# A change to a kernel

A Trainium2 kernel in raw Bass. Each change is traced through the code before it is run; then its result is given, and at the end why.

## The inputs

The reference program's inputs, by name, type and shape:

~~~text
x: float32 [128, 64, 128]
ctx_1024: float32 [128, 64, 128]
L0_attn_Wq: float32 [128, 128]
L0_attn_Wk: float32 [128, 128]
L0_attn_Wv: float32 [128, 128]
L0_attn_Wo: float32 [128, 128]
L0_attn_bo: float32 [128]
L0_ffn_gate: float32 [128, 8]
L0_ffn_experts_w1: float32 [8, 128, 512]
L0_ffn_experts_w2: float32 [8, 512, 128]
L0_ffn_experts_w3: float32 [8, 128, 512]
~~~

## The kernel

This version passes the check below. Parts that the changes do not touch are left out, as marked.

~~~python
from contextlib import ExitStack
import numpy as np
import concourse.bass as bass
from concourse import mybir
from concourse.alu_op_type import AluOpType as ALU
ACT = mybir.ActivationFunctionType
AX = mybir.AxisListType
F32 = mybir.dt.float32
F16 = mybir.dt.float16
BF16 = mybir.dt.bfloat16
I32 = mybir.dt.int32
U32 = mybir.dt.uint32
P = 128
S = 64
NH = 16
HD = 8
UNROLL = 4
RING = 4
TILE = 2 * P
ROW = P + 2
EPS = 1e-5
X_SCALE = 2.0 ** 8
W_SCALE = 2.0 ** 14
H_BOUND = 2.0 ** 15
TINY = 1e-15
def constants(n_tok, n_exp):
# ... lines 27 to 39 left out
    parts = {
# ... lines 41 to 49 left out
        "iota_e": np.broadcast_to(np.arange(n_exp), (P, n_exp)),
        "base_e": np.broadcast_to(np.arange(n_exp) * (n_tok + TILE), (P, n_exp)),
        "spare_ids": 2 * n_tok + p[:, None] + P * np.arange(4 * n_exp)[None, :],
        "ids": 2 * p[:, None] + 2 * P * (np.arange(2 * n_tok // P) // 2) + np.arange(2 * n_tok // P) % 2,
        "tile_no": np.broadcast_to(np.arange(2 * n_tok // TILE + n_exp), (P, 2 * n_tok // TILE + n_exp)),
    }
    where, at = {}, 0
# ... lines 57 to 63 left out
    def __init__(self, eng, i, snaps, off):
        self.eng, self.i, self.snaps, self.off = eng, i, snaps, off
    def slot(self, n):
        return self.off % n
    def number(self, lo=0, hi=None):
        return self.off if self.i is None else self.i * UNROLL + self.off
    def count(self, back=0):
        n = self.off + 1 - back
        if self.i is None:
            return n
        assert n > 0
        key = (UNROLL, n)
        if key not in self.snaps:
            self.snaps[key] = self.eng.snap(self.i * UNROLL + n)
        return self.snaps[key]
    def ring_count(self, per, back=0):
        n = (self.off - back) // RING + 1
        if self.i is None:
            return per * n
        assert n > 0
        key = (per, n)
        if key not in self.snaps:
            self.snaps[key] = self.eng.snap((self.i + n) * per)
        return self.snaps[key]
def wait(item, sem, back=0):
    if item.i is None and item.off + 1 - back <= 0:
        return
    item.eng.wait_ge(sem, item.count(back))
def wait_ring(item, sems, back=0, per=16):
    if item.i is None and item.off - back < 0:
        return
    item.eng.wait_ge(sems[(item.off - back) % RING], item.ring_count(per, back))
def run_steps(eng, n, first, lags, body):
    def alone(s):
        body(lambda lag: Item(eng, None, None, s - lag) if 0 <= s - lag < n else None)
    for s in range(first):
        alone(s)
    if n > first:
        with eng.Fori(0, (n - first) // UNROLL) as i:
            snaps = {}
            for k in range(UNROLL):
                body(lambda lag, k=k: Item(eng, i, snaps, first + k - lag))
    for s in range(n, n + lags):
        alone(s)
def build(nc, x, ctx, w_qkv, wo_by_token, bo, gate, w1, w3, w2, table, where, out):
    n_tok = x.shape[0]
    n_exp, inner = w1.shape[0], w1.shape[2]
    n_chunk = inner // P
    n_duo = n_tok // (2 * P)
    region = n_tok + TILE
    n_tiles = 2 * n_tok // TILE + n_exp
    A_FIRST, A_LAGS = 12, 8
    B_FIRST, B_LAGS = 8, 3
    C_SLICES = 4
    n_chunks_c = n_tok // P // C_SLICES
    C_FIRST, C_LAGS = 8, 2
    assert (n_duo - A_FIRST) % UNROLL == 0 and (n_tiles - B_FIRST) % UNROLL == 0
    xs = nc.dram_tensor("routed_rows", [n_exp * (region + TILE), ROW], F32).ap()
    halves = nc.dram_tensor("token_halves", [2 * n_tok + 2 * n_exp * TILE, P], F32).ap()
# ... lines 123 to 126 left out
    with ExitStack() as stack:
        def sb(name, shape, dt=F32):
            return stack.enter_context(nc.sbuf_tensor(name, [P, *shape], dt))
        def ps(name, n):
            return stack.enter_context(nc.psum_tensor(name, [P, n], F32))
        def sem(name):
            return stack.enter_context(nc.semaphore(name))
        def ring_sem(name):
            return [sem(f"{name}{i}") for i in range(RING)]
        tab = sb("tab", [table.shape[1]])
        def const(name):
            a, b = where[name]
            return tab[:, a:b]
# ... lines 140 to 160 left out
        prod_ev = sb("prod_ev", [2, NH, HD, NH])
# ... lines 162 to 190 left out
        def zero_rows(ap):
            return ap[:, 0:2 * n_exp * ROW].rearrange("p (n c) -> p n c", c=ROW)
        spare_rows = zero_rows(prod_ev[:, :, :, :, :].rearrange("p u i d j -> p (u i d j)"))
        pad_rows = zero_rows(w_new)
        def in_new(at, c):
            return w_new[:, at * RING * 2:(at + c) * RING * 2].rearrange("p (r u c) -> p r u c", r=RING, u=2)
        xg, yw, xh = in_new(0, ROW), in_new(ROW, P), in_new(ROW + P, P)
        x_hl = sb("x_hl", [2, 2, TILE], F16)
        wt = sb("wt", [RING, 2])
        stage_b = prod_qk[:, :, :, :].rearrange("p u d i -> p (u d i)")
# ... lines 201 to 207 left out
        fstat, fmv = sb("fstat", [2, C_SLICES, 6]), sb("fmv", [2, C_SLICES, 2])
        fve, frs = sb("fve", [2, C_SLICES]), sb("frs", [2, C_SLICES])
        XT, SC, YY, TR = ps("XT", 512), ps("SC", 512), ps("YY", 512), ps("TR", 512)
        QKV, KV = ps("QKV", 1024), ps("KV", 1024)
        qkv_ps = QKV[:, :].rearrange("p (u c) -> p u c", u=2)[:, :, 0:3 * P]
        YT, Y = YY[:, 0:2 * P], YY[:, 2 * P:4 * P]
        X2T, LG, RANK = TR[:, 0:2 * P], TR[:, 256:256 + 2 * n_exp], XT[:, 256:256 + 3 * n_exp]
        tab_in, small_in = sem("tab_in"), sem("small_in")
        abs_ready = sem("abs_ready")
        w_in = [sem(f"w_in{n}") for n in range(3)]
        max_ready, mats_ready, max_spread, top_ready, top_kept, inv_ready, scale_ready, hi_ready, lo_ready, exp_scales = (
            sem(n) for n in ("max_ready", "mats_ready", "max_spread", "top_ready", "top_kept", "inv_ready", "scale_ready",
                             "hi_ready", "lo_ready", "exp_scales"))
        consts_ready, pool_consts = sem("consts_ready"), sem("pool_consts")
        xt_done, qkv_done, x2t_done, logit_done, yt_done, y_done, rank_done = (
            sem(n) for n in ("xt_done", "qkv_done", "x2t_done", "logit_done", "yt_done", "y_done",
                             "rank_done"))
        score_done = [sem(f"score_done{u}") for u in range(2)]
        oraw_ready = [sem(f"oraw_ready{u}") for u in range(2)]
        sub_done = sem("sub_done")
        kv_done = [sem(f"kv_done{n}") for n in range(4)]
        xt_ready, qkv_ready, e_ready, og_ready, yt_ready, x2t_ready, ex_ready = (
            sem(n) for n in ("xt_ready", "qkv_ready", "e_ready", "og_ready", "yt_ready", "x2t_ready", "ex_ready"))
        qk_ready = [sem(f"qk_ready{u}") for u in range(2)]
        kvp_ready = [sem(f"kvp_ready{n}") for n in range(4)]
        m_ready, den_ready, rden_ready, on_ready = (
            sem(n) for n in ("m_ready", "den_ready", "rden_ready", "on_ready"))
        lg_ready, mx_ready, ix_ready, oh_ready, ohs_ready, dlt_ready = (
            sem(n) for n in ("lg_ready", "mx_ready", "ix_ready", "oh_ready", "ohs_ready", "dlt_ready"))
        res2_ready, stat2_ready, mv2_ready, res1_ready, stat1_ready, mv1_ready, ret_ready = (
            sem(n) for n in ("res2_ready", "stat2_ready", "mv2_ready", "res1_ready", "stat1_ready", "mv1_ready",
                             "ret_ready"))
        nb_ready, x1_ready, x2_ready, dn_ready, w1_ready, w2_ready = (
            sem(n) for n in ("nb_ready", "x1_ready", "x2_ready", "dn_ready", "w1_ready", "w2_ready"))
        xqa_ready, xqb_ready, xq_ready = (sem(n) for n in ("xqa_ready", "xqb_ready", "xq_ready"))
        posf_ready, cnt_ready, posw_ready, pos_ready = (
            sem(n) for n in ("posf_ready", "cnt_ready", "posw_ready", "pos_ready"))
        xka_ready, xkb_ready, xk_ready, kv_ready, id_ready = (
            sem(n) for n in ("xka_ready", "xkb_ready", "xk_ready", "kv_ready", "id_ready"))
        ev_ready = [sem(f"ev_ready{u}") for u in range(2)]
        ve_ready, rs_ready = sem("ve_ready"), sem("rs_ready")
        x_in, x_res_in, ctx_in, routed_out = (ring_sem(n) for n in ("x_in", "x_res_in", "ctx_in", "routed_out"))
        chain, padi_ready, table_ready, pads_out = sem("chain"), sem("padi_ready"), sem("table_ready"), sem("pads_out")
        spare_ready, spare_out, pads_ready = sem("spare_ready"), sem("spare_out"), sem("pads_ready")
        xg_in, half_out = ring_sem("xg_in"), ring_sem("half_out")
        xgt_done, down_done = sem("xgt_done"), sem("down_done")
        g_done, u_done, sil_ready, hid_ready = (
            [sem(f"{n}{half}") for half in range(2)] for n in ("g_done", "u_done", "sil_ready", "hid_ready"))
        xhi_ready, xlo_ready, xh_ready, hhi_ready, hlo_ready = (
            sem(n) for n in ("xhi_ready", "xlo_ready", "xh_ready", "hhi_ready", "hlo_ready"))
        yw_ready, tok_ready, wt_ready = (sem(n) for n in ("yw_ready", "tok_ready", "wt_ready"))
        fin_in, fin_out = ring_sem("fin_in"), ring_sem("fin_out")
        fsum_ready, fstat_ready, fmv_ready, fve_ready, frs_ready, fout_ready = (
            sem(n) for n in ("fsum_ready", "fstat_ready", "fmv_ready", "fve_ready", "frs_ready", "fout_ready"))
        marks = sb("marks", [6])
        marked = [sem(f"marked{n}") for n in range(6)]
        def stand(it, n):
            wait(it, marked[n], 1)
            if n < 4:
                it.eng.memset(marks[:, n:n + 1], 0.0).then_inc(marked[n], 1)
            else:
                it.eng.tensor_tensor(marks[:, n:n + 1], half_c[:, 0:1], half_c[:, 0:1], ALU.add).then_inc(marked[n], 1)
        def absolute(n):
            return (w1_hl, w3_hl, w2_hl)[n][:, :, :].rearrange("p k i -> p (k i)").bitcast(F32)
        def moments_slot(it, lag):
            return (it.off + lag) % 2
        def wait_norms(c, d, sem, back=0):
            if c:
                wait(c, sem, back)
            else:
                wait(d, sem, back - 1)
        def at_step(at, n):
            it = at(0)
            return it is not None and it.i is None and it.off == n
        MEASURE, SPREAD_MAX, SPLIT, FETCH = (2, 6, 9), (3, 7, 10), (4, 8, 11), (5, 9)
        SPREAD = QKV[:, 3 * P:4 * P]
        def swapped(ap):
            return couples(ap)[:, :, ::-1]
        def couples(ap):
            return ap.rearrange("p (e w) -> p e w", w=2)
        def twice(ap):
            return ap.unsqueeze(1).to_broadcast([P, 2, ap.shape[1]])
        block = stack.enter_context(nc.Block())
        @block.sync
        def _(eng):
            eng.dma_start(tab[:, :], table).then_inc(tab_in, 16)
            eng.dma_start(w_qkv_sb[:, :], w_qkv).then_inc(small_in, 16)
            eng.dma_start(wo_sb[:, :, :], wo_by_token).then_inc(small_in, 16)
            eng.dma_start(bo_sb[:, :], bo).then_inc(small_in, 16)
            eng.dma_start(gate_sb[:, :], gate).then_inc(small_in, 16)
            eng.wait_ge(spare_ready, 1)
            eng.dma_start(xs[n_exp * region:n_exp * (region + TILE), :].rearrange("(n p) c -> p n c", p=P),
                          spare_rows).then_inc(spare_out, 16)
            def step(at):
                if it := at(0):
                    wait(it, xt_done, RING)
                    eng.dma_start(x_sb[:, it.slot(RING), :, :], x_duos[it.number()]).then_inc(x_in[it.slot(RING)], 16)
                if it := at(3):
                    wait(it, y_done, RING)
                    eng.dma_start(x_res[:, it.slot(RING), :, :], x_duos[it.number()]).then_inc(x_res_in[it.slot(RING)], 16)
                    wait(it, kv_ready, RING)
                    wait(it, xkb_ready, RING)
                    eng.dma_start(ctx_sb[:, it.slot(RING), :, :], ctx_duos[it.number()]).then_inc(ctx_in[it.slot(RING)], 16)
            run_steps(eng, n_duo, A_FIRST, A_LAGS, step)
            eng.wait_ge(pads_ready, 1)
            eng.wait_ge(padi_ready, 1)
            for n in range(n_exp // 2):
                row = eng.value_load(pad_i[0:1, n:n + 1], min_val=n * region, max_val=n * region + n_tok)
                eng.dma_start(xs[bass.ds(row, TILE), :].rearrange("(u p) c -> p u c", p=P),
                              pad_rows[:, 2 * n:2 * n + 2, :]).then_inc(pads_out, 16)
            for r in range(RING):
                eng.wait_ge(routed_out[r], 64 * n_duo // RING)
            eng.wait_ge(pads_out, 16 * n_exp)
            eng.wait_ge(spare_out, 16)
            eng.wait_ge(lo_ready, 3)
            eng.wait_ge(table_ready, 1)
            def load_tile(at):
                if t := at(0):
                    row = eng.value_load(tile_base[0:1, bass.ds(t.number(), 1)], min_val=0, max_val=(n_exp - 1) * TILE + n_exp * region)
                    wait(t, xgt_done, RING)
                    wait(t, xh_ready, RING)
                    wait(t, wt_ready, RING)
                    wait(t, tok_ready, RING)
                    eng.dma_start(xg[:, t.slot(RING), :, :],
                                  xs[bass.ds(row, TILE), :].rearrange("(u p) c -> p u c", p=P)).then_inc(xg_in[t.slot(RING)], 16)
            run_steps(eng, n_tiles, B_FIRST, 0, load_tile)
            for r in range(RING):
                eng.wait_ge(half_out[r], 32 * n_tiles // RING)
            def last_norm(at):
                if c := at(0):
                    wait(c, fout_ready, RING)
                    eng.dma_start(fin[:, c.slot(RING), :, :, :],
                                  half_rows[:, bass.ds(c.number() * C_SLICES, C_SLICES), :, :]).then_inc(fin_in[c.slot(RING)], 16)
            run_steps(eng, n_chunks_c, C_FIRST, 0, last_norm)
        @block.tensor
        def _(eng):
            eng.wait_ge(tab_in, 16)
            eng.wait_ge(small_in, 16 * 4)
            eng.wait_ge(consts_ready, 1)
            def step(at):
                z, a, m, y, c, d, e = (at(lag) for lag in (1, 2, 3, 5, 6, 7, 8))
                def kv_sums(n):
                    if n < 2:
                        wait(c, kvp_ready[n + 2], 1)
                    else:
                        wait(c, kvp_ready[n - 2])
                    eng.matmul(KV[:, 512 * (n % 2):512 * (n % 2) + 512], tri,
                               kv[:, c.slot(2), n // 2, 512 * (n % 2):512 * (n % 2) + 512],
                               start=True, stop=True).then_inc(kv_done[n], 1)
                def scores(it, u):
                    wait(it, qk_ready[u])
                    wait(it, e_ready, 1)
                    for n in range(HD):
                        mm = eng.matmul(SC[:, 256 * u:256 * u + 256], ident, prod_qk[:, u, n, :],
                                        start=(n == 0 and u == 0), stop=(n == HD - 1), skip_group_check=True)
                    mm.then_inc(score_done[u], 1)
                if m:
                    scores(m, 1)
                if c:
                    wait(c, kv_ready)
                    kv_sums(0)
                    kv_sums(1)
                if z:
                    wait_ring(z, x_in)
                    wait(z, xt_ready, 1)
                    wait(z, posf_ready, 8)
                    wait(z, cnt_ready, 8)
                    for u in range(2):
                        mm = eng.transpose(XT[:, P * u:P * u + P], x_sb[:, z.slot(RING), u, :], ident)
                    mm.then_inc(xt_done, 1)
                if m:
                    wait(m, m_ready)
                    eng.matmul(SC[:, :].rearrange("p (i j) -> p i j", j=NH), minus,
                               m_sb[:, :, :].rearrange("p u i -> p (u i)").unsqueeze(2).to_broadcast([P, 2 * NH, NH]),
                               start=False, stop=True, skip_group_check=True).then_inc(sub_done, 1)
                if y:
                    wait(y, og_ready)
                    wait(y, res1_ready, 1)
                    for n in range(HD):
                        mm = eng.matmul(YT, wo_sb[:, n, :], o_g[:, :, n, :, :].rearrange("p u g h -> p u (g h)"),
                                        start=(n == 0), stop=(n == HD - 1))
                    mm.then_inc(yt_done, 1)
                if d:
# ... lines 391 to 395 left out
                if z:
                    wait(z, xt_ready)
                    wait(z, qkv_ready, 1)
                    for n in range(3):
                        if at_step(at, SPREAD_MAX[n] + 1):
                            eng.wait_ge(top_ready, n + 1)
                    for u in range(2):
# ... lines 403 to 410 left out
                if c:
                    kv_sums(2)
                    kv_sums(3)
                if y:
                    wait(y, yt_ready)
                    wait_ring(y, x_res_in)
                    for u in range(2):
                        eng.matmul(Y[:, P * u:P * u + P], y_t[:, u, :], ident, start=True, stop=False)
                        mm = eng.matmul(Y[:, P * u:P * u + P], ident, x_res[:, y.slot(RING), u, :], start=False, stop=True)
                    mm.then_inc(y_done, 1)
                if e:
                    wait(e, ohs_ready)
                    o = ohs[:, e.slot(2), :, :]
                    eng.matmul(RANK[:, 0:2 * n_exp], before_bf[:, :], o.rearrange("p u e -> p (u e)"),
                               start=True, stop=False, skip_group_check=True)
                    eng.matmul(RANK[:, n_exp:2 * n_exp], ones_bf[:, :], o[:, 0, :], start=False, stop=True,
                               skip_group_check=True)
                    for u in range(2):
                        mm = eng.matmul(RANK[:, 2 * n_exp:3 * n_exp], ones_bf[:, :], o[:, u, :],
                                        start=(u == 0), stop=(u == 1), skip_group_check=True)
                    mm.then_inc(rank_done, 1)
                if a:
                    scores(a, 0)
                for n in range(3):
                    if at_step(at, SPREAD_MAX[n]):
                        eng.wait_ge(mats_ready, n + 1)
                        wait(z, qkv_ready)
                        eng.matmul(SPREAD, w_mats[:, :], ident, start=True, stop=True).then_inc(max_spread, 1)
            run_steps(eng, n_duo, A_FIRST, A_LAGS, step)
            eng.wait_ge(lo_ready, 3)
            eng.wait_ge(hi_ready, 3)
            eng.wait_ge(table_ready, 1)
            eng.wait_ge(pos_ready, n_duo)
            eng.wait_ge(res1_ready, n_duo)
            XGT, YB = [TR, YY], [XT, SC]
            def hidden_product(out, w_hl, no, x, half):
                for n in range(2):
                    for k, (wp, xp) in enumerate(((0, 0), (0, 1), (1, 0))):
                        mm = eng.matmul(out[:, 512 * half + TILE * n:512 * half + TILE * (n + 1)],
                                        w_hl[:, wp, bass.ds(no * inner + P * (2 * half + n), P)], x_hl[:, x, xp, :],
                                        start=(k == 0), stop=(k == 2))
                return mm
            def tile_step(at):
                t, up, down = at(0), at(1), at(3)
                if up and down:
                    both = eng.value_load(two_exp[0:1, bass.ds(up.number(), 1)], min_val=0, max_val=n_exp * n_exp - 1)
                    up_no, down_no = eng.snap(both // n_exp), eng.snap(both % n_exp)
                elif up or down:
                    up_no = down_no = eng.value_load(tile_exp[0:1, bass.ds((up or down).number(), 1)],
                                                     min_val=0, max_val=n_exp - 1)
                if t:
                    wait_ring(t, xg_in)
                    wait(t, xlo_ready, 2)
                    for u in range(2):
                        mm = eng.transpose(XGT[t.slot(2)][:, P * u:P * u + P], xg[:, t.slot(RING), u, 0:P], ident)
                    mm.then_inc(xgt_done, 1)
                if down:
                    wait(down, hhi_ready)
                    wait(down, hlo_ready)
                    wait(down, yw_ready, 2)
                    for u in range(2):
                        for n in range(n_chunk):
                            cols = bass.ds(down_no * inner + P * n, P)
                            for k, (h, wp) in enumerate(((hid_hi, 0), (hid_lo, 0), (hid_hi, 1))):
                                mm = eng.matmul(YB[down.slot(2)][:, P * u:P * u + P],
                                                h[:, down.slot(2), TILE * n + P * u:TILE * n + P * u + P], w2_hl[:, wp, cols],
                                                start=(n == 0 and k == 0), stop=(n == n_chunk - 1 and k == 2))
                    mm.then_inc(down_done, 1)
                if up:
                    wait(up, xhi_ready)
                    wait(up, xlo_ready)
                    for half in range(2):
                        wait(up, sil_ready[half], 1)
                        hidden_product(QKV, w1_hl, up_no, up.slot(2), half).then_inc(g_done[half], 1)
                        wait(up, hid_ready[half], 1)
                        hidden_product(KV, w3_hl, up_no, up.slot(2), half).then_inc(u_done[half], 1)
            run_steps(eng, n_tiles, B_FIRST, B_LAGS, tile_step)
        @block.scalar
        def _(eng):
            w2_parts = w2.rearrange("e (n p) h -> n p e h", p=P)
            def load_weights(n):
                if n > 0:
                    eng.wait_ge(lo_ready, n)
                if n < 2:
                    eng.dma_start(w_new[:, :].rearrange("p (e i) -> p e i", e=n_exp),
                                  (w1, w3)[n].rearrange("e h i -> h e i")).then_inc(w_in[n], 16)
                else:
                    for k in range(n_chunk):
                        eng.dma_start(w_new[:, :].rearrange("p (e n h) -> p e n h", e=n_exp, n=n_chunk)[:, :, k, :],
                                      w2_parts[k]).then_inc(w_in[n], 16)
            load_weights(0)
            eng.wait_ge(tab_in, 16)
            eng.wait_ge(small_in, 16 * 4)
            def step(at):
                z, a, b, y, c, d = (at(lag) for lag in (1, 3, 4, 5, 6, 7))
                for n in range(2):
                    if at_step(at, FETCH[n]):
                        load_weights(n + 1)
                for n in range(3):
                    if at_step(at, SPLIT[n]):
                        eng.wait_ge(scale_ready, n + 1)
                        eng.activation((w1_hl, w3_hl, w2_hl)[n][:, 0, :], w_new[:, :], ACT.Copy,
                                       scale=w_scale[:, n:n + 1]).then_inc(hi_ready, 1)
                if z:
                    wait(z, xt_done)
                    wait(z, qkv_done, 2)
                    eng.copy(x_t[:, z.slot(2), :, :].rearrange("p u t -> p (u t)"), XT[:, 0:2 * P]).then_inc(xt_ready, 1)
                if d:
                    s, r = d.slot(2), d.slot(RING)
                    wait(d, nb_ready, -1)
                    m = moments_slot(d, 6)
                    wait_ring(d, routed_out, RING, 64)
                    for u in range(2):
                        for k in range(2):
                            ins = eng.activation(xe[:, r, u, k, 0:P], res2[:, s, u, :], ACT.Identity,
                                                 bias=nb[:, m, 1, u:u + 1], scale=rs[:, m, 1, u:u + 1])
                    ins.then_inc(x2_ready, 1)
                if c:
                    s = c.slot(2)
                    wait(c, nb_ready)
                    m = moments_slot(c, 5)
                    wait(c, res2_ready, 2)
                    wait(c, xqb_ready, 2)
                    for u in range(2):
                        ins = eng.activation(x1[:, s, u, :], res1[:, s, u, :], ACT.Identity,
                                             bias=nb[:, m, 0, u:u + 1], scale=rs[:, m, 0, u:u + 1])
                    ins.then_inc(x1_ready, 1)
                if a:
                    wait(a, sub_done)
                    wait(a, ev_ready[1], 2)
                    wait(a, den_ready, 2)
                    eng.activation(e_sb[:, a.slot(2), :, :].rearrange("p u i -> p (u i)"), SC[:, :], ACT.Exp, scale=float(HD) ** -0.5).then_inc(e_ready, 1)
                if y:
                    wait(y, yt_done)
                    wait(y, y_done, 1)
                    for u in range(2):
                        ins = eng.activation(y_t[:, u, :].rearrange("p (b h g) -> p b g h", b=2, h=NH),
                                             YT[:, P * u:P * u + P].rearrange("p (b g h) -> p b g h", b=2, h=NH),
                                             ACT.Identity, bias=bo_sb[:, :])
                    ins.then_inc(yt_ready, 1)
                if d:
                    wait(d, x2t_done)
                    wait(d, logit_done, 2)
                    eng.copy(x2_t[:, d.slot(2), :, :].rearrange("p u t -> p (u t)"), X2T).then_inc(x2t_ready, 1)
                if z:
                    wait(z, qkv_done)
                    wait(z, ev_ready[1], RING)
                    wait(z, qk_ready[1], RING)
                    eng.copy(qkv[:, z.slot(RING), :, :], qkv_ps).then_inc(qkv_ready, 1)
                if b:
                    wait(b, on_ready)
                    wait(b, yt_done, 1)
                    for g in range(P // NH):
                        ins = eng.activation(o_g[:, :, :, g, :], o_n[:, b.slot(2), :, :, :], ACT.Copy,
                                             scale=const("group")[:, g:g + 1])
                    ins.then_inc(og_ready, 1)
                if y:
                    wait(y, y_done)
                    wait(y, x1_ready, 2)
                    eng.copy(res1[:, y.slot(2), :, :].rearrange("p u c -> p (u c)"), Y).then_inc(res1_ready, 1)
                if d:
                    wait(d, dlt_ready)
                    wait(d, w2_ready, 2)
                    eng.activation(ex[:, d.slot(2), :], dlt[:, d.slot(2), :], ACT.Exp).then_inc(ex_ready, 1)
                for n in range(3):
                    if at_step(at, MEASURE[n]):
                        eng.wait_ge(w_in[n], 16 * (1 if n < 2 else n_chunk))
                        eng.activation(absolute(n), w_new[:, :], ACT.Abs).then_inc(abs_ready, 1)
            run_steps(eng, n_duo, A_FIRST, A_LAGS, step)
            eng.wait_ge(pads_ready, 1)
            eng.wait_ge(padi_ready, 1)
            for n in range(n_exp // 2, n_exp):
                row = eng.value_load(pad_i[0:1, n:n + 1], min_val=n * region, max_val=n * region + n_tok)
                eng.dma_start(xs[bass.ds(row, TILE), :].rearrange("(u p) c -> p u c", p=P),
                              pad_rows[:, 2 * n:2 * n + 2, :]).then_inc(pads_out, 16)
            XGT = [TR, YY]
            eng.wait_ge(exp_scales, 1)
            def tile_step(at):
                if t := at(0):
                    wait(t, xgt_done)
                    wait(t, u_done[1], 2)
                    eng.mul(x_hl[:, t.slot(2), 0, :], XGT[t.slot(2)][:, 0:TILE], X_SCALE).then_inc(xhi_ready, 1)
                if t := at(2):
                    wait(t, hid_ready[1])
                    wait(t, down_done, 2)
                    eng.copy(hid_hi[:, t.slot(2), :], hid[:, t.slot(2), :]).then_inc(hhi_ready, 1)
# ... lines 597 to 606 left out
            def store(at):
                if c := at(2):
                    wait(c, fout_ready)
                    eng.dma_start(out_rows[:, bass.ds(c.number() * C_SLICES, C_SLICES), :],
                                  fout[:, c.slot(RING), :, :]).then_inc(fin_out[c.slot(RING)], 16)
# ... lines 612 to 615 left out
        def _(eng):
# ... lines 617 to 619 left out
            eng.tensor_copy(before_bf[:, :], const("before"))
            eng.tensor_copy(cnt[:, :], const("base_e")).then_inc(consts_ready, 1)
            eng.memset(spare_rows[:, :, 0:P + 1], 0.0)
            eng.tensor_copy(spare_rows[:, :, P + 1], const("spare_ids")[:, 2 * n_exp:4 * n_exp]).then_inc(spare_ready, 1)
            eng.wait_ge(consts_ready, 1)
            def spread(it, res, stat, res_ready, stat_ready, mv_ready):
                wait(it, res_ready)
                wait(it, mv_ready, 2)
                for u in range(2):
                    ins = eng.bn_stats(stat[:, it.slot(2), u, :], res[:, it.slot(2), u, :])
                ins.then_inc(stat_ready, 1)
            def moments(it, norm, stat, stat_ready, mv_ready):
                wait(it, stat_ready)
                wait(it, nb_ready, 2 - norm)
                stand(it, norm)
                for u in range(2):
                    ins = eng.bn_aggr(mv[:, moments_slot(it, 5 + norm), norm, u, :], stat[:, it.slot(2), u, :])
                ins.then_inc(mv_ready, 1)
            def step(at):
                a, m, b, y, c, d, e = (at(lag) for lag in (2, 3, 4, 5, 6, 7, 8))
                for n in range(3):
                    if at_step(at, SPLIT[n]):
                        one = slice(n, n + 1)
                        eng.wait_ge(max_spread, n + 1)
# ... lines 644 to 650 left out
                def times_sums(n):
                    u, h0 = n // 2, 8 * (n % 2)
                    wait(c, kv_done[n])
                    qv = xq[:, u, :].rearrange("p (h i) -> p h i", i=HD)[:, h0:h0 + 8, :]
                    eng.tensor_tensor(
                        prod_kv[:, u, 64 * h0:64 * h0 + 512].rearrange("p (h j i) -> p h j i", j=HD, i=HD),
                        KV[:, 512 * (n % 2):512 * (n % 2) + 512].rearrange("p (h j i) -> p h j i", j=HD, i=HD),
                        qv.unsqueeze(2).to_broadcast([P, 8, HD, HD]), ALU.mult).then_inc(kvp_ready[n], 1)
# ... lines 659 to 677 left out
                def divide(u):
                    wait(b, oraw_ready[u])
                    wait(b, rden_ready)
                    wait(b, og_ready, 2)
                    ins = eng.tensor_tensor(o_n[:, b.slot(2), u, :, :].rearrange("p d i -> p i d"),
                                            o_raw[:, u, :].rearrange("p (i d) -> p i d", d=HD),
                                            r_den[:, b.slot(2), u, :].unsqueeze(2).to_broadcast([P, NH, HD]), ALU.mult)
                    if u == 1:
                        ins.then_inc(on_ready, 1)
# ... lines 687 to 760 left out
                def sum_dims(u):
                    wait(c, kvp_ready[2 * u])
                    wait(c, kvp_ready[2 * u + 1])
                    wait(c, res2_ready, 1)
                    ins = eng.tensor_reduce(ret[:, u, :], prod_kv[:, u, :].rearrange("p (d i) -> p d i", i=HD), AX.X, ALU.add)
                    if u == 1:
                        ins.then_inc(ret_ready, 1)
# ... lines 768 to 825 left out
                for n in range(3):
                    if at_step(at, MEASURE[n]):
                        eng.wait_ge(abs_ready, n + 1)
                        eng.tensor_reduce(w_high[:, n:n + 1], absolute(n), AX.X, ALU.max).then_inc(max_ready, 1)
# ... lines 830 to 833 left out
                for n in range(3):
                    if at_step(at, SPLIT[n]):
                        eng.wait_ge(hi_ready, n + 1)
                        hl = (w1_hl, w3_hl, w2_hl)[n]
                        eng.scalar_tensor_tensor(out=hl[:, 1, :], in0=w_new[:, :], scalar=w_scale[:, n:n + 1], in1=hl[:, 0, :],
                                                 op0=ALU.mult, op1=ALU.subtract).then_inc(lo_ready, 1)
                if at_step(at, SPLIT[2]):
                    eng.wait_ge(lo_ready, 3)
                    eng.wait_ge(hi_ready, 3)
# ... lines 843 to 846 left out
            def link(ins):
                links[0] += 1
                ins.then_inc(chain, 1)
                eng.wait_ge(chain, links[0])
# ... lines 851 to 859 left out
            link(eng.tensor_tensor(c_cnt[one, :], cnt[one, :], const("base_e")[one, :], ALU.subtract))
            link(eng.tensor_scalar(c_int[one, :], c_cnt[one, :], float(TILE - 1), None, ALU.add))
            link(eng.tensor_scalar(c_sh[one, :], c_int[one, :], TILE.bit_length() - 1, None, ALU.logical_shift_right))
            link(eng.tensor_copy(n_t[one, :], c_sh[one, :]))
            link(eng.tensor_copy(cum[one, 0:1], n_t[one, 0:1]))
            for n in range(1, n_exp):
                link(eng.tensor_tensor(cum[one, n:n + 1], cum[one, n - 1:n], n_t[one, n:n + 1], ALU.add))
            eng.memset(t_exp[one, :], 0.0)
            link(eng.memset(t_prev[one, :], 0.0))
            no = const("tile_no")[one, :]
            for n in range(n_exp - 1):
                link(eng.tensor_scalar(t_ge[one, :], no, cum[one, n:n + 1], None, ALU.is_ge))
                link(eng.tensor_tensor(t_exp[one, :], t_exp[one, :], t_ge[one, :], ALU.add))
                link(eng.scalar_tensor_tensor(out=t_prev[one, :], in0=t_ge[one, :], scalar=n_t[one, n:n + 1],
                                              in1=t_prev[one, :], op0=ALU.mult, op1=ALU.add))
            link(eng.tensor_tensor(t_prev[one, :], no, t_prev[one, :], ALU.subtract))
            link(eng.tensor_scalar(t_base[one, :], t_exp[one, :], float(region), None, ALU.mult))
            link(eng.scalar_tensor_tensor(out=t_base[one, :], in0=t_prev[one, :], scalar=float(TILE), in1=t_base[one, :],
                                          op0=ALU.mult, op1=ALU.add))
            link(eng.tensor_scalar(t_ge[one, :], no, cum[one, n_exp - 1:n_exp], None, ALU.is_ge))
            link(eng.tensor_scalar(t_dif[one, :], no, float(TILE), float(n_exp * region - TILE * (n_tiles - n_exp)), ALU.mult, ALU.add))
            link(eng.tensor_tensor(t_dif[one, :], t_dif[one, :], t_base[one, :], ALU.subtract))
            link(eng.tensor_tensor(t_dif[one, :], t_dif[one, :], t_ge[one, :], ALU.mult))
            link(eng.tensor_tensor(t_base[one, :], t_base[one, :], t_dif[one, :], ALU.add))
            link(eng.tensor_copy(tile_base[one, :], t_base[one, :]))
            link(eng.tensor_copy(t_dif[one, 0:2], t_exp[one, 0:2]))
            link(eng.scalar_tensor_tensor(out=t_dif[one, 2:n_tiles], in0=t_exp[one, 2:n_tiles], scalar=float(n_exp),
                                          in1=t_exp[one, 0:n_tiles - 2], op0=ALU.mult, op1=ALU.add))
            link(eng.tensor_copy(two_exp[one, :], t_dif[one, :]))
            eng.tensor_copy(tile_exp[one, :], t_exp[one, :]).then_inc(table_ready, 1)
            XGT, YB = [TR, YY], [XT, SC]
            def tile_step(at):
                if t := at(0):
                    wait(t, xhi_ready)
                    eng.scalar_tensor_tensor(out=x_hl[:, t.slot(2), 1, :], in0=XGT[t.slot(2)][:, 0:TILE], scalar=X_SCALE,
                                             in1=x_hl[:, t.slot(2), 0, :], op0=ALU.mult, op1=ALU.subtract).then_inc(xlo_ready, 1)
                if t := at(2):
                    wait(t, hhi_ready)
                    eng.tensor_tensor(hid_lo[:, t.slot(2), :], hid[:, t.slot(2), :], hid_hi[:, t.slot(2), :],
                                      ALU.subtract).then_inc(hlo_ready, 1)
                if t := at(1):
                    s = t.slot(RING)
                    wait_ring(t, xg_in)
                    wait_ring(t, half_out, RING, 32)
                    eng.tensor_copy(tok_i[:, s, :], xg[:, s, :, P + 1]).then_inc(tok_ready, 1)
                    wait(t, yw_ready, RING)
                    eng.tensor_scalar(wt[:, s, :], xg[:, s, :, P], y_scale[:, :], None, ALU.mult).then_inc(wt_ready, 1)
                if t := at(3):
                    s = t.slot(RING)
                    wait(t, down_done)
                    wait(t, xh_ready)
                    wait(t, wt_ready)
                    wait_ring(t, half_out, RING, 32)
                    for u in range(2):
                        ins = eng.scalar_tensor_tensor(out=yw[:, s, u, :], in0=YB[t.slot(2)][:, P * u:P * u + P],
                                                       scalar=wt[:, s, u:u + 1], in1=xh[:, s, u, :], op0=ALU.mult, op1=ALU.add)
                    ins.then_inc(yw_ready, 1)
                if t := at(1):
                    for half in range(2):
                        cols = slice(512 * half, 512 * half + 512)
                        wait(t, u_done[half])
                        wait(t, sil_ready[half])
                        wait(t, hhi_ready, 2)
                        wait(t, hlo_ready, 2)
                        eng.scalar_tensor_tensor(out=hid[:, t.slot(2), cols], in0=KV[:, cols], scalar=hid_scale[:, :],
                                                 in1=sil[:, t.slot(2), cols], op0=ALU.mult, op1=ALU.mult).then_inc(hid_ready[half], 1)
            run_steps(eng, n_tiles, B_FIRST, B_LAGS, tile_step)
            def last_norm(at):
                if c := at(1):
                    s = c.slot(2)
                    wait(c, fsum_ready)
                    wait(c, fmv_ready, 2)
                    for n in range(C_SLICES):
                        ins = eng.bn_stats(fstat[:, s, n, :], fin[:, c.slot(RING), n, 0, :])
                    ins.then_inc(fstat_ready, 1)
                    wait(c, fstat_ready)
                    wait(c, fout_ready, 2)
                    stand(c, 3)
                    for n in range(C_SLICES):
                        ins = eng.bn_aggr(fmv[:, s, n, :], fstat[:, s, n, :])
                    ins.then_inc(fmv_ready, 1)
                if c := at(2):
                    s = c.slot(2)
                    wait(c, frs_ready)
                    wait_ring(c, fin_out, RING)
                    for n in range(C_SLICES):
                        ins = eng.tensor_scalar(fout[:, c.slot(RING), n, :], fin[:, c.slot(RING), n, 0, :], fmv[:, s, n, 0:1], frs[:, s, n:n + 1], ALU.subtract, ALU.mult)
                    ins.then_inc(fout_ready, 1)
            run_steps(eng, n_chunks_c, C_FIRST, C_LAGS, last_norm)
        @block.gpsimd
        def _(eng):
            eng.memset(eps_c[:, :], EPS)
            eng.memset(mv[:, :, :, :], 0.0)
            eng.memset(half_c[:, :], -0.5).then_inc(pool_consts, 1)
            eng.wait_ge(pool_consts, 1)
            eng.wait_ge(tab_in, 16)
            def step(at):
                a, b, c, d, e = (at(lag) for lag in (3, 5, 6, 7, 8))
                if c or d:
                    slot = moments_slot(c, 5) if c else moments_slot(d, 6)
                    if c:
                        wait(c, mv1_ready)
                    if d:
                        wait(d, mv2_ready)
                    wait_norms(c, d, rs_ready, 2)
                    eng.tensor_tensor(ve[:, slot, :, :].rearrange("p k u -> p (k u)"),
                                      mv[:, slot, :, :, 1].rearrange("p k u -> p (k u)"), eps_c[:, 0:4], ALU.add).then_inc(ve_ready, 1)
                    wait_norms(c, d, ve_ready)
                    if c:
                        wait(c, x1_ready, 2)
                    if d:
                        wait(d, x2_ready, 2)
                    eng.tensor_tensor(rs[:, slot, :, :].rearrange("p k u -> p (k u)"),
                                      ve[:, slot, :, :].rearrange("p k u -> p (k u)"), half_c[:, 0:4], ALU.pow).then_inc(rs_ready, 1)
                if b:
                    wait_ring(b, ctx_in)
                    cs = ctx_sb[:, b.slot(RING), :, :]
                    wait(b, xk_ready, 1)
                    eng.tensor_tensor(xk_a[:, :, :], cs, twice(const("ck")), ALU.mult).then_inc(xka_ready, 1)
                    wait(b, xka_ready)
                    wait(b, xkb_ready)
                    wait(b, kv_ready, 1)
                    eng.tensor_tensor(xk[:, :, :], xk_a[:, :, :], xk_b[:, :, :], ALU.add).then_inc(xk_ready, 1)
                    wait(b, xk_ready)
                    wait(b, kv_done[3], 2)
                    for u in range(2):
                        ins = eng.tensor_tensor(
                            kv[:, b.slot(2), u, :].rearrange("p (h j i) -> p h j i", j=HD, i=HD),
                            xk[:, u, :].rearrange("p (h i) -> p h i", i=HD).unsqueeze(2).to_broadcast([P, NH, HD, HD]),
                            cs[:, u, :].rearrange("p (h j) -> p h j", j=HD).unsqueeze(3).to_broadcast([P, NH, HD, HD]),
                            ALU.mult)
                    ins.then_inc(kv_ready, 1)
                if a:
                    s = a.slot(2)
                    wait(a, e_ready)
                    for u in range(2):
                        wait(a, oraw_ready[u], 1)
                        eng.tensor_tensor(
                            prod_ev[:, u, :, :, :],
                            e_sb[:, s, u, :].rearrange("p (i j) -> p i j", j=NH).unsqueeze(2).to_broadcast([P, NH, HD, NH]),
                            qkv[:, a.slot(RING), u, 2 * P:3 * P].rearrange("p (d j) -> p d j", j=NH).unsqueeze(1).to_broadcast([P, NH, HD, NH]),
                            ALU.mult).then_inc(ev_ready[u], 1)
                if e:
                    r = e.slot(RING)
                    wait(e, w2_ready)
                    eng.tensor_copy(xe[:, r, :, :, P + 1],
                                    const("ids")[:, bass.ds(e.number() * 4, 4)].rearrange("p (u k) -> p u k", k=2)
                                    ).then_inc(id_ready, 1)
                    wait(e, pos_ready)
                    wait(e, id_ready)
                    stand(e, 4)
                    for n in range(4):
                        eng.indirect_dma_start(out=xs, out_offset=bass.IndirectOffsetOnAxis(ap=pos[:, r, n:n + 1], axis=0),
                                               in_=xe[:, r, n // 2, n % 2, :], in_offset=None).then_inc(routed_out[r], 16)
            run_steps(eng, n_duo, A_FIRST, A_LAGS, step)
            def scatter_tile(at):
                if t := at(3):
                    s = t.slot(RING)
                    wait(t, yw_ready)
                    wait(t, tok_ready)
                    stand(t, 5)
                    for u in range(2):
                        eng.indirect_dma_start(out=halves, out_offset=bass.IndirectOffsetOnAxis(ap=tok_i[:, s, u:u + 1], axis=0),
                                               in_=yw[:, s, u, :], in_offset=None).then_inc(half_out[s], 16)
            run_steps(eng, n_tiles, B_FIRST, B_LAGS, scatter_tile)
            def last_norm(at):
                if c := at(0):
                    wait_ring(c, fin_in)
                    y = fin[:, c.slot(RING), :, :, :]
                    eng.tensor_tensor(y[:, :, 0, :], y[:, :, 0, :], y[:, :, 1, :], ALU.add).then_inc(fsum_ready, 1)
                if c := at(1):
                    s = c.slot(2)
                    wait(c, fmv_ready)
                    wait(c, frs_ready, 2)
                    eng.tensor_tensor(fve[:, s, :], fmv[:, s, :, 1], eps_c[:, 0:C_SLICES], ALU.add).then_inc(fve_ready, 1)
                    wait(c, fve_ready)
                    wait(c, fout_ready, 2)
                    eng.tensor_tensor(frs[:, s, :], fve[:, s, :], half_c[:, 0:C_SLICES], ALU.pow).then_inc(frs_ready, 1)
            run_steps(eng, n_chunks_c, C_FIRST, C_LAGS, last_norm)
def kernel(x, ctx_1024, L0_attn_Wq, L0_attn_Wk, L0_attn_Wv, L0_attn_Wo, L0_attn_bo, L0_ffn_gate,
           L0_ffn_experts_w1, L0_ffn_experts_w2, L0_ffn_experts_w3):
    import concourse.bacc as bacc
    from concourse.bass_utils import run_bass_kernel_spmd
    shape = x.shape
    n_tok = shape[0] * shape[1]
    n_exp = L0_ffn_experts_w1.shape[0]
    table, where = constants(n_tok, n_exp)
# ... lines 1047 to 1062 left out
    aps = {n: nc.dram_tensor(n, a.shape, mybir.dt.from_np(a.dtype), kind="ExternalInput").ap() for n, a in arrays.items()}
    out = nc.dram_tensor("out", (n_tok, P), F32, kind="ExternalOutput").ap()
# ... lines 1065 to 1068 left out
~~~

## The check

Each version is built for the chip and then run in the instruction-level simulator with its race detector on. The run must end, and the outputs must be finite and agree with the reference within bounds. A version can fail by a data race, a semaphore race, a deadlock, NaN or inf, wrong values, a read of memory that it has not written, or a refusal by the build. The simulator fills memory that was never written with NaN and refuses most reads of bytes that still belong to an earlier tile.

## Change 1, to the kernel above

~~~diff
--- before.py
+++ after.py
@@ -295,9 +295,6 @@
             eng.dma_start(wo_sb[:, :, :], wo_by_token).then_inc(small_in, 16)
             eng.dma_start(bo_sb[:, :], bo).then_inc(small_in, 16)
             eng.dma_start(gate_sb[:, :], gate).then_inc(small_in, 16)
-            eng.wait_ge(spare_ready, 1)
-            eng.dma_start(xs[n_exp * region:n_exp * (region + TILE), :].rearrange("(n p) c -> p n c", p=P),
-                          spare_rows).then_inc(spare_out, 16)
             def step(at):
                 if it := at(0):
                     wait(it, xt_done, RING)
@@ -498,11 +495,15 @@
                     for k in range(n_chunk):
                         eng.dma_start(w_new[:, :].rearrange("p (e n h) -> p e n h", e=n_exp, n=n_chunk)[:, :, k, :],
                                       w2_parts[k]).then_inc(w_in[n], 16)
-            load_weights(0)
             eng.wait_ge(tab_in, 16)
             eng.wait_ge(small_in, 16 * 4)
             def step(at):
                 z, a, b, y, c, d = (at(lag) for lag in (1, 3, 4, 5, 6, 7))
+                if at_step(at, 0):
+                    load_weights(0)
+                    eng.wait_ge(spare_ready, 1)
+                    eng.dma_start(xs[n_exp * region:n_exp * (region + TILE), :].rearrange("(n p) c -> p n c", p=P),
+                                  spare_rows).then_inc(spare_out, 16)
                 for n in range(2):
                     if at_step(at, FETCH[n]):
                         load_weights(n + 1)
@@ -953,6 +954,7 @@
             eng.memset(half_c[:, :], -0.5).then_inc(pool_consts, 1)
             eng.wait_ge(pool_consts, 1)
             eng.wait_ge(tab_in, 16)
+            eng.wait_ge(spare_out, 16)
             def step(at):
                 a, b, c, d, e = (at(lag) for lag in (3, 5, 6, 7, 8))
                 if c or d:
~~~

### Trace

1. The hunks in order.
   - Sync: removes `eng.wait_ge(spare_ready, 1)` and the DMA from `spare_rows` into the tail of `xs`, which raised `spare_out` by 16.
   - Scalar, before the steps: removes `load_weights(0)`, which writes `w_new` and raises `w_in[0]`.
   - Scalar, in `step`: under `at_step(at, 0)` adds `load_weights(0)`, the `spare_ready` wait and the spare DMA raising `spare_out`.
   - GpSimd: adds `eng.wait_ge(spare_out, 16)` before its steps.

2. How often does the new block run? `at_step` asks for `it is not None and it.i is None and it.off == n`, with `it = at(0)`. At s=0, `0 <= 0 < n` gives an Item with i None and off 0, so the block runs. At s=1 to 11 off is 1 to 11, so it does not. In `Fori` the Item has i set, so it does not. In the tail s >= n, so `at(0)` is None. It runs exactly once: `spare_out` ends at 16 and `w_in[0]` at 16, as before.

3. Is `w_in[0]` still raised before its reader? `MEASURE[0]` is step 2 on the same scalar stream, and it does `eng.wait_ge(w_in[n], 16 * ...)` before the `ACT.Abs` read of `w_new`. The load is now issued after the waits for `tab_in` and `small_in`, both raised by sync DMAs with no wait in front of them. With n=0, `load_weights` skips its `lo_ready` wait. The load is later, still before step 2, and nothing printed touches `w_new` earlier.

4. Can the waits form a cycle? Scalar at step 0 needs `spare_ready` = 1. Vector raises it on its last preamble copy into `spare_rows`, before `eng.wait_ge(consts_ready, 1)`, itself met by vector's own earlier copy. Lines 617 to 619 of vector's start are left out. GpSimd raises `pool_consts` on the `half_c` memset ahead of the new wait, so a vector wait on that is met. GpSimd then stalls until the scalar DMA lands. Scalar's step 0 has no Item for z, a, b, y, c or d, and needs nothing from GpSimd's steps. The chain is sync table load, vector preamble, scalar DMA, GpSimd. It has no back edge in the printed lines.

5. Does the DMA read finished bytes? Vector writes columns 0 to P by `memset` and column P+1 by `tensor_copy(...).then_inc(spare_ready, 1)`. Columns 0 to 129 make up ROW = 130. The Trainium skill describes the VectorE queue as strict FIFO, and the increment sits on the second writer. Scalar waits for that same increment before issuing, so the source is ordered just as sync had it.

6. Who overwrites `spare_rows` while the DMA may still be reading? They are a view of `prod_ev`. GpSimd's block `if a:` writes `prod_ev[:, u, ...]` first at step 3, where a is number 0. Its waits there are `e_ready` and, with back 1, `oraw_ready[u]`, which is skipped for off 0. Neither names `spare_out`. Moving the DMA to another queue could have opened a gap here, but GpSimd now holds `spare_out` >= 16 before step 0. The skill's DMA page says the full 16 means all the data has landed, so the read of `prod_ev` is finished. Vector's uses of `prod_ev` lie partly in left-out lines; a read of products there comes after `ev_ready`, hence after this wait.

7. Destination rows: the DMA writes `xs[n_exp*region : n_exp*(region+TILE)]`. The indirect scatters into `xs` come from GpSimd at e, first at step 8, after the new wait. Pad writes reach at most n*region + n_tok + TILE = (n+1)*region, so for n = n_exp-1 they stop where the spare rows begin. Tile loads on sync still follow `eng.wait_ge(spare_out, 16)`. All are ordered or disjoint.

8. Which ordering leaves with the removed sync wait? Sync's first x loads no longer follow vector's preamble. They write `x_sb`, whose first reader is the PE transpose after `x_in`. `x_res` and `ctx_sb` are filled at lag 3 and read after their ring semaphores. No printed preamble write touches these buffers.

9. Is the moved DMA legal? It is a plain float32 SBUF-to-HBM copy with partitions in dim 0. The Trainium skill lists ACT beside SP as an HWDGE issuer. The semaphore starts at 0, gains 16 from one DMA and is never cleared, so both waits for 16 have one meaning. Shapes are unchanged.

10. Weighing: no failure follows from the printed lines. The riskiest access is GpSimd's first `prod_ev` write against the scalar-issued read, closed by `eng.wait_ge(spare_out, 16)`. The remaining doubt is a wait in vector's left-out preamble. The forecast is a pass.

Verdict before the run: it passes the check (chance of passing: 92 in 100).

### Result

The version passed the check.

## Why change 1 passed

A near version failed with a data race:

~~~text
RaceCondition: Single-core race (core 0)
WRITE(prod_ev) without proper synchronization with prior op READ(prod_ev) that updates spare_out to 16, but this WRITE only waited on spare_out >= 0. The prior op is SDMA packets on HWDGE queue of Activation (qActDynamicHW) engines 0,1,2,3,4,5,6,7,8,9,10,11,12,13,14,15 (#1 on engine 0).
Prior Instruction I-4018 : ACT DMACopy wait:S[spare_ready]>=1 out=[dt.float32@routed_rows_set+8785920:[[130, 128], [16640, 16], [1, 130]]] in=[dt.float32@prod_ev_set:[[4096, 128], [130, 16], [1, 130]]] queue=qActDynamicHW mode=Copy oob_is_err=True cce_op=AluOpType.bypass single_packet=False ant_dge_precooked=True  update:S[spare_out]+=16
[cut]
~~~

From that version to this one:

~~~diff
--- before.py
+++ after.py
@@ -955,4 +955,5 @@
             eng.wait_ge(pool_consts, 1)
             eng.wait_ge(tab_in, 16)
+            eng.wait_ge(spare_out, 16)
             def step(at):
                 a, b, c, d, e = (at(lag) for lag in (3, 5, 6, 7, 8))
~~~

The weak place is `prod_ev`. `spare_rows` is a view of it, the spare DMA reads it, and GpSimd overwrites it at step 3 (`prod_ev[:, u, :, :, :]`). That write's own printed waits, `e_ready` and `oraw_ready[u]`, do not name `spare_out`. The added `eng.wait_ge(spare_out, 16)` stands before every GpSimd step and closes it.

The near version lacks that one line. Its message names the pair: WRITE(prod_ev) against the READ(prod_ev) of the DMA on `qActDynamicHW`, where the write "only waited on spare_out >= 0". The rule is the message's, and the Trainium skill agrees: only the full 16 of a DMA shows that all its data has landed.

The kernel before the change has no such GpSimd wait. What likely protected it is the queue. The spare DMA preceded the x loads on sync, and `x_in` gates the transposes that lead, partly through left-out lines, to `e_ready`. The Trainium skill says that when a later descriptor of one engine's queue completes, an earlier one has finished reading. On the Activation queue `load_weights(0)` is issued ahead of the spare DMA and the next load waits for step 5, so no later completion covers the read by step 3.

On a chip. No chip run of this version is shown, and a pass in the simulator leaves that open.

The trace in hindsight. The forecast was right, and step 6 decided it by putting `spare_out` >= 16 ahead of the first `prod_ev` write. Its remark that "Moving the DMA to another queue could have opened a gap" is borne out by the near version. Step 8, listing what leaves with the sync lines, passed over the likely loss: the x loads queued behind the spare DMA. Recounted: the new block runs once, a is number 0 at step 3, e at step 8, and the last pad ends at n_exp*region at most. Step 4 left lines 617 to 619 open; the pass settles that they make no deadlock in the simulator. Step 6 also left vector's hidden uses of `prod_ev` open; no race was reported on them.

To carry over. When a DMA moves to another HWDGE queue (SP or ACT), list who overwrites its source and check that each writer, a later DMA on that same queue aside, is now ordered, directly or through other engines, behind a wait for that DMA's full completion count or for a later completion on the new queue that covers the read, since order inherited from later DMAs on the old queue does not move with it.
